# A change to a kernel

A Trainium2 kernel in raw Bass. Each change is traced through the code before it is run; then its result is given, and at the end why.

## The inputs

From the reference program:

~~~python
kernel_name = 'mk_decoder_postln_d1_seqx_r4_9bbc1a'
~~~

The reference program's inputs, by name, type and shape:

~~~text
x: float32 [8, 256, 512]
ctx_512: float32 [8, 256, 128]
L0_attn_Wq: float32 [512, 512]
L0_attn_Wk: float32 [512, 128]
L0_attn_Wv: float32 [512, 128]
L0_attn_Wo: float32 [512, 512]
L0_xattn_Wq: float32 [512, 512]
L0_xattn_Wkv_expand: float32 [1024, 128]
L0_xattn_Wout: float32 [512, 512]
L0_ffn_amp_w: float32 [512, 512]
L0_ffn_amp_b: float32 [512]
L0_ffn_ph_w: float32 [512, 512]
L0_ffn_ph_b: float32 [512]
L0_ffn_ent_w: float32 [2, 512, 2048]
L0_ffn_ent_b: float32 [2, 2048]
L0_ffn_ent_pw: float32 [2, 2048, 512]
L0_ffn_ent_pb: float32 [2, 512]
L0_ffn_path_w: float32 [2, 2, 512, 512]
L0_ffn_path_b: float32 [2, 2, 512]
L0_ffn_phase: float32 [2, 2, 512]
L0_ffn_ln3_g: float32 [2, 512]
L0_ffn_ln3_b: float32 [2, 512]
L0_ffn_ln4_g: float32 [2, 512]
L0_ffn_ln4_b: float32 [2, 512]
~~~

## The kernel

This version passes the check below. Parts that the changes do not touch are left out, as marked.

~~~python
from contextlib import ExitStack
import concourse.bass as bass
from concourse import mybir
F32 = mybir.dt.float32
F32R = mybir.dt.float32r
BF16 = mybir.dt.bfloat16
ALU = mybir.AluOpType
ACT = mybir.ActivationFunctionType
AX = mybir.AxisListType
P = 128
B, S, D = 8, 256, 512
L = 128
NH, HD = 16, 32
NKV = 4
KT = D // P
TT = S // P
# ... lines 17 to 22 left out
NB = B * S // (BT * P)
# ... lines 24 to 30 left out
KV = NKV * HD
# ... lines 32 to 41 left out
class Plan:
# ... lines 43 to 49 left out
    def after(self, it=0):
# ... lines 51 to 65 left out
        bank, k = self.at[name]
# ... lines 67 to 86 left out
def wait_alone(eng, sem, value, s_passed):
    eng.wait_ge(sem, value)
    eng.sem_inc(s_passed, 1)
# ... lines 90 to 95 left out
def build(nc, A):
    with ExitStack() as whole:
        def sem(name):
            return whole.enter_context(nc.semaphore(name))
        def sb(ctx, name, shape, dt=F32):
            return ctx.enter_context(nc.sbuf_tensor(name, shape, dt))
        banks = [whole.enter_context(nc.psum_tensor(f"bank{i}", [P, 512], F32)) for i in range(8)]
# ... lines 103 to 107 left out
        s_const, s_passed = sem("s_const"), sem("s_passed")
        with ExitStack() as ctx:
            attention_phase(nc, ctx, sb, sem, A, banks, zone, zone_raw, xb0, ident, s_const, s_passed)
        with ExitStack() as ctx:
            ffn_phase(nc, ctx, sb, sem, A, banks, zone, xb0, ident, s_passed)
class Turn:
    def __init__(self, before, own, after, base, r=None, stride=0):
        self.before, self.own, self.after = before, own, after
        self.base, self.r, self.stride = base, r, stride
        self.par = base % 2
        self.unit, self.units = 0, 0
    def lin(self, per, off=0):
        const = per * self.base + off
        return const if self.r is None else self.r * (per * self.stride) + const
    def groups(self, first, per=1, off=0):
        return self.lin(per * NG, per * (first + 1) + off)
    def steps(self):
        return NG if self.own else 2
    def copied_by_scalar(self):
        return (0,) if self.own == "self" else (0, 1)
    def scored(self, i):
        return self.own is not None
    def turned(self, i):
        return i > 0 if self.before is None else (self.own is not None or i == 0)
    def closed(self, i):
        return i > 1 if self.before is None else (self.own is not None or i < 2)
    def group_kind(self, i):
        return self.own if i >= 0 else self.before
    def fillers(self, i):
        own, after = self.own, self.after
# ... lines 138 to 170 stand in the diff
        n = self.unit
        for j, slot in enumerate(out):
            told = []
            for name in slot:
                if name != U:
                    told.append(name)
                    continue
                told.append(("fu", n))
                row = {1: n // 4 * 2 + 3, 3: n // 4 * 2 + 4}.get(n % 4, NL * ET)
                if row < NL * ET:
                    told.append(("sp", row))
                n += 1
            out[j] = told
        self.units = n - self.unit
        return out[i]
    def products(self):
        return [item for i in range(self.steps()) for item in self.fillers(i) if item[0] not in NO_PRODUCT]
NO_PRODUCT = ("sp", "gs")
PROLOGUE = [("sk", 0), ("sq", 0), ("sq", 1)]
SPLIT = ("sk", "sq", "ck", "cq", "x1t")
STACKED = ("sk", "sq", "ck", "cq")
P_BANKS = (3, 4)
T_BANKS, O_BANK = (5, 6), 7
class Products:
    def __init__(self, full, drained, s_hi):
        self.full, self.drained, self.s_hi = full, drained, s_hi
# ... lines 197 to 220 left out
    def tile(self, t, name, banks):
        return banks[P_BANKS[self.bank(t, name)]]
# ... lines 223 to 238 left out
def attention_phase(nc, ctx, sb, sem, A, banks, zone, zone_raw, acc, ident, s_const, s_passed):
# ... lines 240 to 244 left out
    xT_raw = raw[:, 1, :, :].rearrange("p z (k s) -> p (z k) s", s=S)
# ... lines 246 to 249 left out
    xT = sb(ctx, "xT", [P, 2, 2, KT, S], F32R)
    ctx_raw = sb(ctx, "ctx_raw", [P, S])
    ctxT = sb(ctx, "ctxT", [P, 2, S], F32R)
    stage = sb(ctx, "stage", [P, HG, 2, S], F32R)
    kstage = sb(ctx, "kstage", [P, 2, 2 * S], F32R)
    K3 = 3 * HD
    q3 = sb(ctx, "q3", [P, NG, HG, S], F32R)
    k3 = sb(ctx, "k3", [P, NG // 2, HG, 2, S], F32R)
    sv = sb(ctx, "sv", [P, 2, TT, KV])
    bias_sums = [bias_sum[:, :], sv[:, :, :, :].rearrange("p b t k -> p (b t k)")]
    cv = sb(ctx, "cv", [P, TT, D])
    PW = S // 2 + S
    UNITS = "ABC"
# ... lines 263 to 268 left out
    rT = sb(ctx, "rT", [P, 2, S])
    o32 = sb(ctx, "o32", [P, 2, S])
    oT = sb(ctx, "oT", [P, 2, 2, NG, S], F32R)
# ... lines 272 to 277 left out
    mask = sb(ctx, "mask", [P, S])
# ... lines 279 to 285 left out
    s_pb, s_pbm, s_pbst = sem("s_pb"), sem("s_pbm"), sem("s_pbst")
# ... lines 287 to 296 left out
    s_O, s_rT, s_o = sem("s_O"), sem("s_rT"), sem("s_o")
# ... lines 298 to 300 left out
    pr = Products([sem("s1_full0"), sem("s1_full1")], [sem("s1_drained0"), sem("s1_drained1")], sem("s1_hi"))
# ... lines 302 to 314 left out
    for ts in ([first], selfs, [last_self], [first_cross], *([t] for t in crosses), [last_cross], [flush]):
        for t in ts:
            if len(ts) == 2:
                t.r, t.rounds, t.stride = 0, ROUNDS, 2
            t.unit = unit_at
            t.fillers(0)
            unit_at += t.units
            for i in range(t.steps()):
                unit_turn.update({name[1]: t for name in t.fillers(i) if name[0] == "fu"})
        pr.turn(ts)
    assert unit_at == 2 * ET * NL
    def every_turn(eng, body):
        body(first)
        with eng.Fori(0, ROUNDS) as r:
            for t in selfs:
                t.r = r
                body(t)
        body(last_self)
        body(first_cross)
        for t in crosses:
            body(t)
        body(last_cross)
        body(flush)
    U = len(UNITS)
    raw_at, w_raw = 0, {}
    tiles = zone[:, :].rearrange("p (k h z d) -> p k h z d", k=4, h=2, z=2)
    gates = zone[:, :].rearrange("p (h c) -> p h c", h=2)
    for n, width in (("w_k", KT * KV), ("w_q", KT * D), ("w_v", KT * KV), ("w_o", KT * D)):
        w_raw[n] = zone_raw[:, raw_at:raw_at + width]
        raw_at += width
# ... lines 345 to 355 stand in the diff
                   for c in range(0, w_raw[n].shape[1], D)]
    CROSS_PIECES = [("w_ckv", 0, OFF_CKV)] + [("w_cq", c, OFF_CQ + c * D) for c in range(KT)] + [("w_ckv", 1, OFF_CKV + D)] + \
                   [("w_cout", c, OFF_COUT + c * D) for c in range(KT)]
    KEYS, QUERIES, VALUES, OUTPUTS = 1, 1 + KT, 2 + KT, 2 + 2 * KT
    C_KEYS, C_QUERIES, C_VALUES, C_OUTPUTS = OUTPUTS + 1, OUTPUTS + 1 + KT, OUTPUTS + 2 + KT, OUTPUTS + 2 + 2 * KT
    def split_at(t, i, early):
# ... lines 362 to 369 stand in the diff
    with nc.Block() as block:
        @block.sync
        def _(q):
            xT_of = A["xT"].rearrange("(k p) (b s) -> b p k s", p=P, b=B)
            ctx_of = A["ctxT"].rearrange("p (b s) -> b p s", b=B)
            x_of, x1_of, x2_of = (A[n].rearrange("b (t p) d -> b p t d", p=P) for n in ("x", "x1", "x2"))
            def load_weights(n):
                k = w_raw[n].shape[1] // A[n].shape[1]
                q.dma_start(w_raw[n].rearrange("p (k n) -> p k n", k=k), A[n].rearrange("(k p) n -> p k n", p=P)).then_inc(s_wraw[n], 16)
            def load_piece(n):
                name, k, _ = CROSS_PIECES[n]
                if n >= PARKED + 2:
                    wait_alone(q, s_wlo, OUTPUTS + n - 2 + 1, s_passed)
                src = A[name][:, k * D:(k + 1) * D] if name == "w_ckv" else A[name][k * P:(k + 1) * P, :]
                home, s_home, _ = piece_home(n)
                q.dma_start(home, src).then_inc(s_home, 16)
            def load_row(row):
                if row >= RR:
                    wait_alone(q, s_flo, row - RR + 1, s_passed)
                    wait_alone(q, s_fb, row - RR + 1, s_passed)
                l, kt = divmod(row, ET)
                for z, n in enumerate(("ent_wT", "ent_pw")):
                    q.dma_start(raw[:, row % RR, z, :], A[n][l, kt * P:(kt + 1) * P, :]).then_inc(s_fraw[row % RR], 16)
            def load_gate(g):
                if g < GR:
                    wait_alone(q, s_flo, NL * ET, s_passed)
# ... lines 396 to 423 left out
            def store(t):
                wait_alone(q, s_norm, t.lin(TT), s_passed)
                to = x1_of[t.lin(1, -1)] if t.before == "self" else x2_of[t.lin(1, -1 - B)]
                q.dma_start(to, xres[:, :, :]).then_inc(s_xo, 16)
                wait_alone(q, s_xo, t.lin(16), s_passed)
            def stack_q(t, name, n):
# ... lines 430 to 432 left out
                if n.base > 0:
                    wait_alone(q, s_S, n.lin(U * NG, U * (i + 1 - NG)), s_passed)
                for row, part in enumerate((0, 1, 0)):
                    q.dma_start(q3[row:K3:3, i, :, :].bitcast(F32), stage[:, i, part, :].bitcast(F32)).then_inc(s_qst[i], 16)
            def stack_k(t, name, n):
                kind, i = name
                pr.wait_drained(q, t, name)
                q.sem_inc(s_passed, 1)
                if kind == "sk" and n.base > 1:
                    wait_alone(q, s_S, n.lin(U * NG, -U * NG), s_passed)
                if kind == "ck":
                    wait_alone(q, s_S, n.lin(U * NG, U * (2 * i + 2 - NG)), s_passed)
                for row, part in enumerate((0, 0, 1)):
                    rows = slice(row, K3, 3)
                    if kind == "sk":
                        q.dma_start(k3[rows, n.par, :, 1, :].bitcast(F32), kstage[:, part, 0:S].bitcast(F32)).then_inc(s_kst, 16)
                    else:
                        q.dma_start(k3[rows, i, :, :, :].rearrange("p j g s -> p j (g s)").bitcast(F32), kstage[:, part, :].bitcast(F32)).then_inc(s_kst, 16)
            def next_turn(t):
                return Turn(None, None, None, t.base + 1, t.r, t.stride)
            def stack(t, name):
                n = t if name[0] in ("sq", "cq") and name[1] >= 2 else next_turn(t)
                if name[0] in ("sk", "ck"):
                    stack_k(t, name, n)
                elif name[0] in ("sq", "cq"):
                    stack_q(t, name, n)
            for name in PROLOGUE:
                stack(pro, name)
            def body(t):
                if t is first:
# ... lines 463 to 469 stand in the diff
                        pr.wait_full(q, last_self, ("x1t", TT - 1))
                        q.sem_inc(s_passed, 1)
                    else:
                        wait_alone(q, s_wlo, C_OUTPUTS, s_passed)
                    q.dma_start(x1b[:, :, :], x1_of[t.lin(1, 1 - B)]).then_inc(s_x1, 16)
                if t.own == "cross" and t.after == "cross":
                    wait_alone(q, s_cs, t.lin(1, 1 - B), s_passed)
                    q.dma_start(ctx_raw[:, :], ctx_of[t.lin(1, 1 - B)]).then_inc(s_ctx, 16)
                def between(i):
                    if i == 0 and t.after == "self" and t is not first:
                        wait_alone(q, s_xs, t.lin(1, 1), s_passed)
                        q.dma_start(xT_raw, xT_of[t.lin(1, 1)]).then_inc(s_xT, 16)
                    if i == 0 and t.before:
                        src = x_of[t.lin(1, -1)] if t.before == "self" else x1_of[t.lin(1, -1 - B)]
                        q.dma_start(xres[:, :, :], src).then_inc(s_x, 16)
                    if i == 0 and t is first:
                        load_weights("w_o")
                        q.dma_start(ctx_raw[:, :], ctx_of[0]).then_inc(s_ctx, 16)
                        q.dma_start(eb[:, :].rearrange("p (l k) -> p l k", l=NL), A["ent_b"].rearrange("l p k -> p l k")).then_inc(s_eb, 16)
                        wait_alone(q, s_mod, MOD_LINKS, s_passed)
                        q.dma_start(A["mod"].rearrange("(n p) -> n p", p=P), wave16).then_inc(s_modst, 16)
                    if i == 1 and t is first:
                        wait_alone(q, s_modst, 16, s_passed)
# ... lines 493 to 511 stand in the diff
                    if t is first_cross and i in (1, 2):
                        if i == 1:
                            pr.wait_full(q, t, ("x1t", TT - 1))
                            q.sem_inc(s_passed, 1)
                        load_piece(PARKED + 2 * i - 2)
                        load_piece(PARKED + 2 * i - 1)
                    if t in crosses[:-1] and i == 2:
                        pr.wait_full(q, t, ("x1t", TT - 1))
                        q.sem_inc(s_passed, 1)
                        q.dma_start(x1b[:, :, :], x1_of[t.lin(1, 2 - B)]).then_inc(s_x1, 16)
                    if t is last_cross and i == 0:
                        for g in range(GR):
                            load_gate(g)
                    if t is last_cross and i == 1:
                        for m in range(KT):
                            wait_alone(q, s_fd[m], 16 * NL, s_passed)
                        q.dma_start(acc[:, :, :], A["x2"].rearrange("(n b) (t p) d -> n p (b t) d", p=P, b=BT // TT)[0]).then_inc(s_xb0, 16)
                for i in range(t.steps()):
                    for name in t.fillers(i):
                        if name[0] == "sp":
                            if name[1] == 0:
                                store_path(t)
                                wait_alone(q, s_pst, 16 * B, s_passed)
                            if name[1] + RR - 1 < NL * ET:
                                load_row(name[1] + RR - 1)
                        elif name[0] == "gs":
# ... lines 538 to 547 left out
                if t.before:
# ... lines 549 to 551 left out
        def _(g):
# ... lines 553 to 558 left out
            g.affine_select(out=mask[:, P:S], in_=mask[:, P:S], compare_op=ALU.is_ge, fill=MASKED, base=0,
# ... lines 560 to 571 left out
            def body(t):
                def copies(i):
                    n = t.groups(i)
# ... lines 575 to 577 left out
                def split_output(i):
                    n = t.groups(i)
                    wait_alone(g, s_o, n, s_passed)
                    par = t.par if i >= 0 else 1 - t.par
                    split(oT[:, par, 0, i % NG, :], oT[:, par, 1, i % NG, :], o32[:, i % 2, :], s_oh, s_os, n)
                def split_x():
                    wait_alone(g, s_xT, t.lin(16, 32), s_passed)
                    split(xT[:, 1 - t.par, 0, :, :], xT[:, 1 - t.par, 1, :, :], xT_raw, s_xh, s_xs, t.lin(1, 1), parts=KT)
                def split_ctx():
                    if t.own == "cross":
                        pr.wait_full(g, t, ("cv", TT - 1))
# ... lines 589 to 613 left out
                    if t is first:
                        g.wait_ge(s_modb, 16)
                    for w in range(NP):
                        for c in halves:
                            ins = g.tensor_tensor(pair[:, w, c], pair[:, w, c], modb[:, NP * t.par + w, c], ALU.mult)
                    ins.then_inc(s_pm, 1)
                    wait_alone(g, s_pm, t.lin(1, 1), s_passed)
                    for c in halves:
                        ins = g.tensor_tensor(pair[:, 0, c], pair[:, 0, c], pair[:, 1, c], ALU.add)
                    ins.then_inc(s_pc, 1)
                def path_bias(l):
                    g.wait_ge(s_pb, 16)
                    for n in range(NP * l, NP * (l + 1)):
                        for c in halves:
                            ins = g.tensor_tensor(acc[:, n, c], acc[:, n, c], modb[:, n, c], ALU.mult)
                    ins.then_inc(s_pbm, 1)
                    g.wait_ge(s_pbm, 2 * l + 1)
                    for c in halves:
                        ins = g.tensor_tensor(acc[:, NP * l, c], acc[:, NP * l, c], acc[:, NP * l + 1, c], ALU.add)
                    ins.then_inc(s_pbm, 1)
                for i in range(t.steps()):
                    if t.turned(i):
                        copies(i - 1)
                    if t.closed(i):
                        split_output(i - 2)
                    if t.own == "self" and i == (2 if t is last_self else 3):
# ... lines 640 to 645 stand in the diff
                        elif name[0] == "sp":
# ... lines 647 to 654 stand in the diff
        @block.scalar
        def _(s):
            def weights(first, last):
                for n in range(first, last):
                    if n < OUTPUTS:
                        name, off, src = SELF_PIECES[n]
                        s.wait_ge(s_wraw[name], 16)
                    else:
                        m = n - OUTPUTS
                        off, (src, s_home, value) = CROSS_PIECES[m][2], piece_home(m)
                        s.wait_ge(s_home, value)
                    s.activation(W[:, 0, off:off + D], src, ACT.Copy).then_inc(s_whi, 1)
            def hi(t, name, out, scale=1.0):
                pr.wait_full(s, t, name)
                src = pr.tile(t, name, banks)[:, 0:512 if len(out.shape) == 3 else out.shape[1]]
                if len(out.shape) == 3:
                    src = src.rearrange("p (k s) -> p k s", k=KT)
                s.activation(out, src, ACT.Copy, scale=scale).then_inc(pr.s_hi, 1)
            def values(t, name, out):
                pr.wait_full(s, t, name)
                pr.drain(t, name, s.activation(out, pr.tile(t, name, banks)[:, 0:out.shape[1]], ACT.Copy))
            def projection(t, name):
                kind, i = name
                if kind in ("sq", "cq"):
                    uses = t.lin(LOADS, LOADS if i < 2 else 0)
                    if t.base > 0 or (i < 2 and t.base == 0):
                        s.wait_ge(s_qst[i], uses)
                    hi(t, name, stage[:, i, 0, :], SCALE)
                elif kind == "sk":
                    if t.base >= 0:
                        s.wait_ge(s_kst, t.lin(LOADS, LOADS))
                    hi(t, name, kstage[:, 0, 0:S])
                elif kind == "ck":
                    s.wait_ge(s_kst, t.lin(2 * LOADS, LOADS * (B + i) - 2 * LOADS * (B - 1)))
                    hi(t, name, kstage[:, 0, :])
                elif kind == "x1t":
                    hi(t, name, xT[:, 1 - t.par, 0, :, i * P:(i + 1) * P])
                elif kind == "sv":
                    values(t, name, sv[:, t.par, i, :])
                elif kind == "cv":
                    values(t, name, cv[:, i, :])
                elif kind == "sp":
                    row_hi(i)
                elif kind == "gs":
# ... lines 699 to 701 left out
                    s.activation(gates[:, 0, i * D:(i + 1) * D], gate_raw[:, i % GR, :], ACT.Copy).then_inc(s_ghi, 1)
            def row_hi(row):
                if row == 0:
                    s.wait_ge(s_wlo, OUTPUTS)
                if row == 2:
                    s.wait_ge(s_wlo, OUTPUTS + PARKED)
# ... lines 708 to 712 left out
                s.activation(tiles[:, row % 4, 0, :, :], raw[:, row % RR, :, :], ACT.Copy).then_inc(s_fhi, 1)
# ... lines 714 to 716 left out
            s.activation(xT[:, 0, 0, :, :], xT_raw, ACT.Copy).then_inc(s_x0, 1)
            weights(0, QUERIES)
            for name in PROLOGUE:
                projection(pro, name)
            weights(QUERIES, VALUES)
            def body(t):
                def step(i):
                    def exponentials(u):
                        if t.turned(i):
                            s.wait_ge(s_T, t.groups(i - 2, U, u + 1))
                        s.wait_ge(s_max, t.groups(i - 1, U, u + 1))
                        heads = range(HG) if u == 0 else range(2 * (u - 1), 2 * u)
                        width, qt = (P, 0) if u == 0 else (S, 1)
                        for c, j in enumerate(heads):
                            ins = s.activation(prob[:, u, c * width:(c + 1) * width], banks[u][:, c * width:(c + 1) * width], ACT.Exp,
                                               scale=-1.0, bias=nmax[:, i % 2, qt, j:j + 1], accum_out=den[:, i % 2, qt, j:j + 1])
                        ins.then_inc(s_exp, 1)
                    def copy(u):
                        s.wait_ge(s_T, t.groups(i - 2, U, u + 1))
                        bank = banks[T_BANKS[(U * (i - 1) + u) % 2]]
                        if u == 0:
                            if t.closed(i):
                                s.wait_ge(s_O, t.groups(i - 2))
                            out, src = probT[:, :, 0:P], bank[:, :].rearrange("p (j q) -> p j q", j=HG)
                        else:
                            out, src = probT[:, 2 * (u - 1):2 * u, P:PW], bank[:, :].rearrange("p (j q) -> p j q", j=2)
                        s.activation(out, src, ACT.Copy).then_inc(s_cp[u], 1)
                    for u in range(U):
                        if u in t.copied_by_scalar() and t.turned(i):
# ... lines 746 to 751 stand in the diff
                    for name in t.fillers(i):
                        projection(t, name)
                    if t is first_cross and i == 2:
                        pr.wait_full(s, t, ("wo", TT - 1))
                    weights(*split_at(t, i, False))
            every_turn(s, body)
        @block.vector
        def _(v):
            def weights(first, last):
                for n in range(first, last):
                    if n < OUTPUTS:
                        _, off, src = SELF_PIECES[n]
                    else:
                        off, src = CROSS_PIECES[n - OUTPUTS][2], piece_home(n - OUTPUTS)[0]
                    v.wait_ge(s_whi, n + 1)
                    v.tensor_tensor(W[:, 1, off:off + D], src, W[:, 0, off:off + D].bitcast(F32), ALU.subtract).then_inc(s_wlo, 1)
            def lo(t, name, hi, out, scale=1.0):
                pr.wait_hi(v, t, name)
                src = pr.tile(t, name, banks)[:, 0:512 if len(out.shape) == 3 else out.shape[1]]
                if len(out.shape) == 3:
                    src = src.rearrange("p (k s) -> p k s", k=KT)
                pr.drain(t, name, v.scalar_tensor_tensor(out, src, scale, hi.bitcast(F32), ALU.mult, ALU.subtract))
            def projection(t, name):
                kind, i = name
                if kind in ("sq", "cq"):
                    lo(t, name, stage[:, i, 0, :], stage[:, i, 1, :], SCALE)
                elif kind == "sk":
                    lo(t, name, kstage[:, 0, 0:S], kstage[:, 1, 0:S])
                elif kind == "ck":
                    lo(t, name, kstage[:, 0, :], kstage[:, 1, :])
                elif kind == "x1t":
                    x1T = xT[:, 1 - t.par, :, :, i * P:(i + 1) * P]
                    lo(t, name, x1T[:, 0, :, :], x1T[:, 1, :, :])
                elif kind == "sp":
# ... lines 786 to 800 left out
            def add_unit(t, name):
# ... lines 802 to 804 left out
                if chunk == 0:
# ... lines 806 to 809 left out
                    ins = v.tensor_copy(acc[:, m, :], pr.tile(t, name, banks)[:, :])
                else:
                    pr.wait_drained(v, unit_turn[n - KT], ("fu", n - KT))
                    ins = v.tensor_tensor(acc[:, m, :], pr.tile(t, name, banks)[:, :], acc[:, m, :], ALU.add)
# ... lines 814 to 826 left out
                link(v.scalar_tensor_tensor(wave16, turns16, -c, wave16, ALU.mult, ALU.add))
            link(v.tensor_scalar(wave16, wave16, PI / 4, 3.1415925, ALU.add, ALU.min))
            link(v.tensor_scalar(wave16, wave16, -3.1415925, None, ALU.max))
            v.wait_ge(s_sin, 1)
            link(v.tensor_scalar(wave16, wave16, 2 ** 0.5, None, ALU.mult))
            v.wait_ge(s_x0, 1)
            v.tensor_tensor(xT[:, 0, 1, :, :], xT_raw, xT[:, 0, 0, :, :].bitcast(F32), ALU.subtract).then_inc(s_xs, 1)
            weights(0, QUERIES)
            for name in PROLOGUE:
                projection(pro, name)
            weights(QUERIES, VALUES)
            def body(t):
                def maxima(i, u):
                    wait_alone(v, s_S, t.groups(i - 1, U, u + 1), s_passed)
                    width, qt = (P, 0) if u == 0 else (S, 1)
                    for c, j in enumerate(range(HG) if u == 0 else range(2 * (u - 1), 2 * u)):
                        scored = banks[u][:, c * width:(c + 1) * width]
                        ins = v.tensor_tensor_reduce(scored, scored, mask[:, S - width:S], scale=-1.0, scalar=3e38, op0=ALU.add, op1=ALU.min,
                                                     accum_out=nmax[:, i % 2, qt, j:j + 1])
                    ins.then_inc(s_max, 1)
                def probT_tile(i, u):
                    v.wait_ge(s_T, t.groups(i - 1, U, u + 1))
                    bank = banks[T_BANKS[(U * i + u) % 2]]
                    v.tensor_copy(probT[:, 2 * (u - 1):2 * u, P:PW], bank[:, :].rearrange("p (j q) -> p j q", j=2)).then_inc(s_cp[u], 1)
                def reciprocals(i):
                    v.wait_ge(s_exp, t.groups(i, U))
# ... lines 853 to 861 stand in the diff
                    v.tensor_tensor(o32[:, i % 2, :], bank[:, 0:S], rT[:, i % 2, :], ALU.mult).then_inc(s_o, 1)
                def step(i):
                    for u in range(U):
                        if t.scored(i):
# ... lines 866 to 872 stand in the diff
                def add_and_measure(name):
                    kind, i = name
                    n = t.lin(TT, i + 1 - TT)
                    pr.wait_full(v, t, name)
                    v.wait_ge(s_x, t.lin(16))
                    ins = v.tensor_tensor(xres[:, i, :], pr.tile(t, name, banks)[:, :], xres[:, i, :], ALU.add)
                    pr.drain(t, name, ins)
                    pr.wait_drained(v, t, name)
                    v.bn_stats(stats[:, i, :], xres[:, i, :]).then_inc(s_bn, 1)
                    wait_alone(v, s_bn, n, s_passed)
                    v.bn_aggr(mv[:, i, :], stats[:, i, :]).then_inc(s_agg, 1)
                    return n, i
# ... lines 885 to 894 stand in the diff
                                normalise(*ready)
# ... lines 896 to 902 stand in the diff
            v.wait_ge(s_norm, B * 2 * TT)
        @block.tensor
        def _(t_):
            def feature_major(t, name, w, src, kts, at=0):
                pr.wait_free(t_, t, name)
                pr.filled(t, name, split_products(t_, pr.tile(t, name, banks)[:, 0:S], w, src, kts))
            def token_major(t, name, src, w, kts, width):
                pr.wait_free(t_, t, name)
                pr.filled(t, name, split_products(t_, pr.tile(t, name, banks)[:, 0:width], src, w, kts))
            def weight(off, h, row, first_, n):
                return W[:, h, off + row * D + first_:off + row * D + first_ + n]
            def project_out(t, name, off):
                kind, i = name
                par = 1 - t.par
                pr.wait_free(t_, t, name)
                if i == 0:
                    t_.wait_ge(s_os, t.lin(NG))
                pr.filled(t, name, split_products(t_, pr.tile(t, name, banks)[:, :], lambda h, c: oT[:, par, h, c, i * P:(i + 1) * P],
                                                  lambda h, c: weight(off, h, c, 0, D), range(KT)))
            def fused(t, name):
                n = name[1]
                chunk, m = n // KT, n % KT
                row, cols = 2 * chunk, slice(m * P, (m + 1) * P)
                starts = chunk % (ET // 2) == 0
                pr.wait_free(t_, t, name)
                t_.wait_ge(s_flo, row + 2)
                bank = pr.tile(t, name, banks)
# ... lines 930 to 934 left out
            def projection(t, name):
                kind, i = name
                tok, own, nxt = slice(i * P, (i + 1) * P), t.par, 1 - t.par
                if kind == "sk":
                    t_.wait_ge(s_xs, t.lin(1, 2))
                    feature_major(t, name, lambda h, c: W[:, h, OFF_K + c * KV:OFF_K + (c + 1) * KV], lambda h, c: xT[:, nxt, h, c, :], range(KT))
                elif kind == "sv":
                    token_major(t, name, lambda h, c: xT[:, own, h, c, tok], lambda h, c: W[:, h, OFF_V + c * KV:OFF_V + (c + 1) * KV], range(KT), KV)
                elif kind in ("sq", "cq"):
                    par, off = nxt if i < 2 else own, OFF_Q if kind == "sq" else OFF_CQ
                    if kind == "cq" and i == 0:
                        for u in range(TT):
                            pr.wait_drained(t_, t, ("x1t", u))
                    feature_major(t, name, lambda h, c: weight(off, h, c, i * P, P), lambda h, c: xT[:, par, h, c, :], range(KT))
                elif kind == "ck":
# ... lines 950 to 952 left out
                    for g in (0, 1):
                        ins = split_products(t_, pr.tile(t, name, banks)[:, g * S:(g + 1) * S], lambda h, c: weight(OFF_CKV, h, 0, (2 * i + g) * P, P),
                                             lambda h, c: ctxT[:, h, :], [0], first=g == 0)
                    pr.filled(t, name, ins)
                elif kind == "cv":
# ... lines 958 to 960 left out
                elif kind == "wo":
                    project_out(t, name, OFF_WO)
                elif kind == "wout":
                    project_out(t, name, OFF_COUT)
                elif kind == "x1t":
# ... lines 966 to 968 left out
                    for c in range(KT):
                        ins = t_.transpose(pr.tile(t, name, banks)[:, c * P:(c + 1) * P], x1b[:, i, c * P:(c + 1) * P], ident[:, :])
                    pr.filled(t, name, ins)
            t_.wait_ge(s_xs, 1)
            for name in PROLOGUE:
                t_.wait_ge(s_wlo, KEYS if name[0] == "sk" else QUERIES)
                projection(pro, name)
            t_.wait_ge(s_wlo, VALUES)
            t_.wait_ge(s_const, 5)
            def body(t):
# ... lines 979 to 989 left out
                def scores(i, u, kh, qh):
                    bank = banks[u]
                    if t.turned(i):
                        t_.wait_ge(s_exp, t.groups(i - 2, U, u + 1))
                    width, at = (P, 0) if u == 0 else (S, P)
# ... lines 995 to 998 left out
                def transposes(i, u):
                    t_.wait_ge(s_exp, t.groups(i - 1, U, u + 1))
                    if u == 2:
                        t_.wait_ge(s_cp[0], t.groups(i))
                    elif t.before or i > 0:
                        t_.wait_ge(s_cp[u + 1], t.groups(i - 1))
                    bank = banks[T_BANKS[(U * i + u) % 2]]
# ... lines 1006 to 1008 left out
                def outputs(i):
                    n = t.groups(i)
                    bank = banks[O_BANK]
# ... lines 1012 to 1014 left out
                    for u in range(U):
                        t_.wait_ge(s_cp[u], n)
                    if t.before or i > 0:
                        t_.wait_ge(s_o, t.groups(i - 1))
                    if i == 0:
                        for u in range(TT):
                            pr.wait_drained(t_, t, ("sv" if own == "self" else "cv", u))
                    for kt in range(2):
                        for j in range(HG):
                            v_ = cv[:, kt, HD * (HG * g + j):HD * (HG * g + j + 1)] if own == "cross" else sv[:, par, kt, HD * j:HD * (j + 1)]
                            t_.matmul(bank[HD * j:HD * (j + 1), kt * P:S], v_, probT[:, j, kt * S:S + kt * P],
                                      start=kt == 0, stop=kt == 1, skip_group_check=True)
                    t_.wait_ge(s_wide, n)
                    for qt in range(TT):
                        ins = t_.transpose(bank[:, S + qt * P:S + (qt + 1) * P], rwide[:, i % 2, qt, :], ident[:, :])
                    ins.then_inc(s_O, 1)
                for i in range(t.steps()):
                    if t.scored(i):
                        kh, qh = stacked(i)
                    for u in range(U):
# ... lines 1035 to 1038 left out
                        if u == 0 and t.closed(i):
                            outputs(i - 2)
                    for name in t.fillers(i):
                        if t is last_self and name in (("ck", 0), ("cq", 0)):
                            t_.wait_ge(s_wlo, C_KEYS if name[0] == "ck" else C_QUERIES)
                        if t is first_cross and name == ("cv", 0):
                            t_.wait_ge(s_wlo, C_VALUES)
                        if name in (("wo", 0), ("wout", 0)):
                            t_.wait_ge(s_wlo, OUTPUTS if name[0] == "wo" else C_OUTPUTS)
# ... lines 1048 to 1065 left out
def ffn_phase(nc, ctx, sb, sem, A, banks, zone, xb0, ident, s_passed):
# ... lines 1067 to 1096 left out
    s_id, s_whi, s_wlo = sem("s3_id"), sem("s3_whi"), sem("s3_wlo")
# ... lines 1098 to 1125 left out
    for b in range(NB):
        plans.append(ring(plans[-1].after(), ffn_order(b == NB - 1)))
# ... lines 1128 to 1136 left out
    with nc.Block() as block:
# ... lines 1138 to 1218 left out
        def _(s):
            s.preload_act_table_set("silu_and_others")
            s.wait_ge(s_c, 4)
            def stage_hi(n):
# ... lines 1223 to 1225 left out
                for c in range(KT):
                    at = (n * KT + c) * D
                    s.activation(W[:, 0, at:at + D], stage_raw[n][:, c, :], ACT.Copy).then_inc(s_whi, 1)
            def x2T_hi(k, i):
                k.wait_full(("xt", i))
                bank = banks[k.plan.bank(("xt", i))][:, :].rearrange("p (k s) -> p k s", k=KT)
                s.activation(xT[:, 0, :, i * P:(i + 1) * P], bank, ACT.Copy).then_inc(s_hi, 1)
            def gates(k, block):
# ... lines 1234 to 1236 left out
                for m in range(KT):
# ... lines 1238 to 1241 left out
                    k.drain(("ph", m), s.activation(wave[:, m % 2, :], banks[k.plan.bank(("ph", m))][:, :], ACT.Tanh, bias=cols[:, KT + m:KT + m + 1]))
# ... lines 1243 to 1247 left out
                    k.drain(("amp", m), s.activation(amp[:, m % 2, :], banks[k.plan.bank(("amp", m))][:, :], ACT.Tanh, bias=half_ampb[:, m:m + 1], scale=0.5))
                    s.wait_ge(s_h0, n)
                    s.activation(hT[:, 0, m, :], wave[:, m % 2, :], ACT.Copy, scale=SQRT_HALF).then_inc(s_h0hi, 1)
# ... lines 1251 to 1258 left out
            s.wait_ge(s_wlo, 2 * NL * KT)
            def body(b, plan, last):
                k = Banks(s, plan, 0)
                def hT_of(u):
# ... lines 1263 to 1265 left out
                    bank = banks[plan.bank(("tr", u))]
# ... lines 1267 to 1272 left out
                    s.activation(hT[:, 0, :, i * P:(i + 1) * P], ht[:, u % HT, :, :], ACT.Copy).then_inc(s_hhi, 1)
# ... lines 1274 to 1282 left out
        def _(v):
            def x2T_lo(k, i, n):
                v.wait_ge(s_hi, n)
                bank = banks[k.plan.bank(("xt", i))][:, :].rearrange("p (k s) -> p k s", k=KT)
# ... lines 1287 to 1294 left out
            def stage_lo(n):
                for c in range(KT):
                    at = (n * KT + c) * D
                    v.wait_ge(s_whi, n * KT + c + 1)
                    v.tensor_tensor(W[:, 1, at:at + D], stage_raw[n][:, c, :], W[:, 0, at:at + D].bitcast(F32), ALU.subtract).then_inc(s_wlo, 1)
# ... lines 1300 to 1304 left out
            for m in range(KT):
# ... lines 1306 to 1308 left out
                if m == 1:
                    v.wait_ge(s_sums, 16 * (NL + 1))
                    for l in range(NL):
                        k.wait_full(("eb", l))
                        k.drain(("eb", l), v.tensor_tensor(bias[:, 2 * l, :], banks[plan_pro.bank(("eb", l))][:, :], ent_bias[:, l, :], ALU.add))
# ... lines 1314 to 1316 left out
            v.wait_ge(s_wlo, 2 * NL * KT)
            for l in range(NL):
                k.wait_drained(("eb", l))
            def body(b, plan, last):
# ... lines 1321 to 1326 left out
                def normalise(u, s_done):
                    i = u % BT
                    v.wait_ge(s_rstd, b * LN + number[u])
                    v.tensor_scalar(y[:, i, :], y[:, i, :], mv[:, i, 0:1], rstd[:, i, 1:2], ALU.subtract, ALU.mult).then_inc(s_done, 1)
                def unit(u):
# ... lines 1332 to 1335 left out
                    k.drain(("mm", u), v.tensor_tensor(y[:, i, :], banks[plan.bank(("mm", u))][:, :], bias[:, s_, :], ALU.add))
                    if u >= 1:
                        normalise(u - 1, s_norm)
# ... lines 1339 to 1356 left out
                normalise(UN, s_fin)
                normalise(UN - 1, s_norm)
                finish(2)
                normalise(UN + 1, s_fin)
# ... lines 1361 to 1363 left out
                normalise(UN + 2, s_fin)
                if not last:
                    h0(k, b + 1, 1)
                normalise(UN + 3, s_fin)
# ... lines 1368 to 1372 left out
        def _(t):
            def x2T(k, i, b):
                k.wait_free(("xt", i))
                for c in range(KT):
                    ins = t.transpose(banks[k.plan.bank(("xt", i))][:, c * P:(c + 1) * P], xb[b % 2][:, i, c * P:(c + 1) * P], ident[:, :])
                k.filled(("xt", i), ins)
            def gate(k, name, m):
                k.wait_free((name, m))
                k.filled((name, m), gate_products(t, banks[k.plan.bank((name, m))], gate_w, xT, name, m))
# ... lines 1382 to 1386 left out
            for m in range(KT):
                for name in ("ph", "amp"):
                    gate(k, name, m)
                if m == 1:
                    t.wait_ge(s_c, 4)
                    t.wait_ge(s_sums, 16 * (NL + 1))
                    for l in range(NL):
                        k.wait_free(("eb", l))
                        k.filled(("eb", l), t.matmul(banks[plan_pro.bank(("eb", l))][:, :], ones[:, :], sums[:, l, :], start=True, stop=True))
            def body(b, plan, last):
                k = Banks(t, plan, 0)
                def mm(u, cs):
                    s_, i = divmod(u, BT)
                    off = (OFF_ENT, OFF_PATH)[s_ % 2][s_ // 2]
                    if cs[0] == 0:
                        k.wait_free(("mm", u))
                        if b == 0:
                            t.wait_ge(s_wlo, KT * (s_ + 1))
                    ins = split_products(t, banks[plan.bank(("mm", u))][:, :], lambda h, c: hT[:, h, c, i * P:(i + 1) * P],
# ... lines 1406 to 1408 left out
                def transpose_norm(u):
                    t.wait_ge(s_norm, b * UN + (u + 1))
                    k.wait_free(("tr", u))
                    for c in range(KT):
                        ins = t.transpose(banks[plan.bank(("tr", u))][:, c * P:(c + 1) * P], y[:, u % BT, c * P:(c + 1) * P], ident[:, :])
# ... lines 1414 to 1436 left out
def layout(inputs):
# ... lines 1438 to 1444 left out
    wo = a["attn_Wo"].reshape(NKV, NH // NKV, HD, D).transpose(1, 0, 2, 3).reshape(D, D)
    col = lambda v: v.reshape(-1, P).T
    g3, b3, g4, b4 = (a[f"ffn_{n}"] for n in ("ln3_g", "ln3_b", "ln4_g", "ln4_b"))
    return {
        "x": x,
        "xT": c(x.reshape(B * S, D).T),
        "ctxT": c(a["ctx_512"].reshape(B * S, L).T),
# ... lines 1452 to 1454 left out
        "w_o": c(wo),
# ... lines 1456 to 1470 left out
def kernel(**inputs):
# ... lines 1472 to 1476 left out
    A["out"] = nc.dram_tensor("out", (B, S, D), F32, kind="ExternalOutput").ap()
    for n, shape in (("x1", (B, S, D)), ("x2", (B, S, D)), ("fd", (NL, 2, P, KT + 1, D)), ("mod", (NL * NP * D,))):
# ... lines 1479 to 1482 left out
~~~

## The check

Each version is built for the chip and then run in the instruction-level simulator with its race detector on. The run must end, and the outputs must be finite and agree with the reference within bounds. A version can fail by a data race, a semaphore race, a deadlock, NaN or inf, wrong values, a read of memory that it has not written, or a refusal by the build. The simulator fills memory that was never written with NaN and refuses most reads of bytes that still belong to an earlier tile. The race detector takes semaphore waits and drains, with what follows from them, as order. Queue order serves between TensorE's matmuls and transposes, except in the row-tile case below; on another engine it does not order a compute instruction's write after an earlier compute instruction's read, whatever the distance. It also counts as data races, when nothing orders them, two engines on one PSUM bank and 32-partition quadrant, reads included; two matmuls from different row tiles of one tiling mode into one bank and quadrant; and two Pool instructions in which different Q7 cores both read or both write the same 16 partitions, the cores being counted from each operand's start partition. A wait on an engine's compute instruction covers its earlier compute instructions. Most reads of SBUF or PSUM bytes last written under another tensor's name are refused, padding included.

## Change 1, to the kernel above

~~~diff
--- before.py
+++ after.py
@@ -138,33 +138,34 @@
         wo = {"self": "wo", "cross": "wout", None: None}[self.before]
         U, out = ("fu", None), [[], [], [], []]
         if own == "self":
-            out[0] += [("sv", 0), ("sq", 2)]
-            out[1] += [("sv", 1), ("sq", 3)]
+            out[0] += [("sv", 0), ("sq", 2), ("sv", 1)]
+            out[1] += [("sq", 3)]
+            if wo:
+                out[1] += [(wo, 0)]
             if after == "self":
+                out[2] += [("sk", 0), ("sq", 0)]
                 if wo:
-                    out[2] += [(wo, 0)]
                     out[3] += [(wo, 1)]
-                out[2] += [("sk", 0), ("sq", 0)]
                 out[3] += [("sq", 1)]
             else:
                 out[1] += [("x1t", 0), ("x1t", 1)]
-                out[2] += [("wo", 0), ("ck", 0), ("cq", 0), ("sp", 0), ("sp", 1)]
+                out[2] += [("ck", 0), ("cq", 0), ("sp", 0), ("sp", 1)]
                 out[3] += [("wo", 1), ("cq", 1), ("ck", 1), ("sp", 2)]
         elif own == "cross" and after:
             out[0] += [U, U, ("cq", 2), U]
             if wo == "wo":
-                out[1] += [U, ("cq", 3), U, ("cv", 0), ("cv", 1), ("x1t", 0), ("x1t", 1), U, ("wo", 0)]
-                out[2] += [U, ("ck", 0), U, ("cq", 0), ("wo", 1)]
+                out[1] += [U, ("cq", 3), U, ("wo", 0), ("cv", 0), ("cv", 1), ("x1t", 0), U, ("x1t", 1)]
+                out[2] += [U, ("wo", 1), ("ck", 0), U, ("cq", 0)]
                 out[3] += [U, U, ("cq", 1), ("ck", 1)]
             else:
                 out[1] += [U, ("cq", 3), U, ("cv", 0), ("cv", 1), ("x1t", 0), ("x1t", 1)]
                 out[2] += [U, ("wout", 0), ("ck", 0), U, ("cq", 0)]
                 out[3] += [U, ("wout", 1), U, ("cq", 1), ("ck", 1)]
         elif own == "cross":
-            out[0] += [("cq", 2)]
-            out[1] += [("cq", 3), ("cv", 0), ("cv", 1), ("gs", 0), ("gs", 1)]
-            out[2] += [("wout", 0), ("gs", 2), ("gs", 3)]
-            out[3] += [("wout", 1), ("gs", 4), ("gs", 5)]
+            out[0] += [("cq", 2), ("cq", 3)]
+            out[1] += [("cv", 0), ("cv", 1), ("wout", 0), ("gs", 0), ("gs", 1)]
+            out[2] += [("wout", 1), ("gs", 2), ("gs", 3)]
+            out[3] += [("gs", 4), ("gs", 5)]
         else:
             out[0] += [("gs", 6), ("gs", 7)]
             out[1] += [("wout", 0), ("wout", 1)]
@@ -345,11 +346,12 @@
     s_wraw = {n: sem(f"s_raw_{n}") for n in w_raw}
     PARKED = 2 + KT
     parked = zone_raw[:, 2 * 4 * D:2 * 4 * D + PARKED * D].rearrange("p (n d) -> p n d", n=PARKED)
+    PARKING = [2, 3, 0, 1, 4, 5]
     modb = zone_raw[:, 3 * 4 * D:4 * 4 * D].rearrange("p (n d) -> p n d", n=NL * NP)
     s_wring = [sem(f"s_wring{i}") for i in range(PARKED + 2)]
     def piece_home(n):
         if n < PARKED:
-            return parked[:, n, :], s_wring[n], 16
+            return parked[:, PARKING[n], :], s_wring[n], 16
         return x1b[:, n % 2, :], s_wring[PARKED + n % 2], 16 * ((n - PARKED) // 2 + 1)
     s_whi, s_wlo = sem("s_whi"), sem("s_wlo")
     SELF_PIECES = [(n, off + c, w_raw[n][:, c:c + D]) for n, off in (("w_k", OFF_K), ("w_q", OFF_Q), ("w_v", OFF_V), ("w_o", OFF_WO))
@@ -362,8 +364,7 @@
         if t is first and i >= 2 and not early:
             return VALUES + 2 * (i - 2), VALUES + 2 * (i - 1)
         if t is last_self:
-            return {(0, False): (OUTPUTS, C_KEYS), (1, False): (C_KEYS, C_KEYS + 2), (2, True): (C_KEYS + 2, C_QUERIES),
-                    (3, True): (C_QUERIES, C_VALUES)}.get((i, early), (0, 0))
+            return {(0, False): (OUTPUTS, C_KEYS), (1, False): (C_KEYS, C_QUERIES), (2, False): (C_QUERIES, C_VALUES)}.get((i, early), (0, 0))
         if t is first_cross and i >= 2 and not early:
             return C_VALUES + 2 * (i - 2), C_VALUES + 2 * (i - 1)
         return 0, 0
@@ -463,7 +464,9 @@
                     wait_alone(q, s_xs, 1, s_passed)
                     q.dma_start(xT_raw, xT_of[1]).then_inc(s_xT, 16)
                 if t is last_self:
-                    load_piece(0)
+                    wait_alone(q, s_wlo, OUTPUTS, s_passed)
+                    load_piece(2)
+                    load_piece(3)
                     q.dma_start(x1b[:, :, :], x1_of[0]).then_inc(s_x1, 16)
                 if t in (first_cross, crosses[0]):
                     if t is first_cross:
@@ -493,19 +496,20 @@
                         q.dma_start(modb, A["mod"].partition_broadcast(P).rearrange("p (n d) -> p n d", d=D)).then_inc(s_modb, 16)
                         q.dma_start(pair, A["path_w"][0][0]).then_inc(s_pw, 16)
                     if i == 2 and t is first:
+                        load_piece(0)
+                        load_piece(1)
                         q.dma_start(acc[:, :, :], A["path_b"].rearrange("l w d -> (l w d)").partition_broadcast(P).rearrange("p (n d) -> p n d", d=D)).then_inc(s_pb, 16)
                     if i == 1 and t.own == "self" and t.after == "self" and t is not first:
                         load_path(t)
                     if t is last_self and i == 0:
                         load_path(t)
-                        for n in range(1, 4):
-                            load_piece(n)
+                        wait_alone(q, s_pbm, 2, s_passed)
+                        load_piece(4)
+                        load_piece(5)
                     if t is last_self and i == 1:
                         for l in range(NL):
                             wait_alone(q, s_pbm, 2 * l + 2, s_passed)
                             q.dma_start(A["fd"][l, 1][:, KT, :], acc[:, NP * l, :]).then_inc(s_pbst, 16)
-                        for n in range(4, PARKED):
-                            load_piece(n)
                         wait_alone(q, s_xs, B, s_passed)
                         for row in range(RR - 1):
                             load_row(row)
@@ -640,6 +644,8 @@
                         path()
                     if t is last_self and i < NL:
                         path_bias(i)
+                    if i == 1 and t.after == "self":
+                        split_x()
                     for name in t.fillers(i):
                         if name[0] in ("wo", "wout"):
                             rstd_of(name)
@@ -647,8 +653,6 @@
                             row_lo(name[1])
                         elif name[0] == "gs":
                             gate_lo(name[1])
-                    if i == 1 and t.after == "self":
-                        split_x()
                     if i == 1 and t.after == "cross":
                         split_ctx()
             every_turn(g, body)
@@ -746,6 +750,12 @@
                             copy(u)
                         if t.scored(i):
                             exponentials(u)
+                        if u == 0 and t.closed(i):
+                            n = t.groups(i - 2)
+                            s.wait_ge(s_O, n)
+                            if t.before or i > 2:
+                                s.wait_ge(s_o, t.groups(i - 3))
+                            s.activation(rT[:, i % 2, :], banks[O_BANK][:, S:2 * S], ACT.Copy).then_inc(s_rT, 1)
                 for i in range(t.steps()):
                     step(i)
                     weights(*split_at(t, i, True))
@@ -853,9 +863,7 @@
                     v.reciprocal(rden[:, i % 2, :, :], den[:, i % 2, :, :]).then_inc(s_rden, 1)
                 def output(i):
                     n = t.groups(i)
-                    v.wait_ge(s_O, n)
                     bank = banks[O_BANK]
-                    v.tensor_copy(rT[:, i % 2, :], bank[:, S:2 * S]).then_inc(s_rT, 1)
                     v.wait_ge(s_rT, n)
                     if t.before or i >= 2:
                         v.wait_ge(s_os, t.groups(i - 2))
@@ -866,7 +874,7 @@
                             maxima(i, u)
                         if u == 0 and t.turned(i):
                             reciprocals(i - 1)
-                        if u == 0 and t.closed(i):
+                        if u == 1 and t.closed(i):
                             output(i - 2)
                         if u not in t.copied_by_scalar() and t.turned(i):
                             probT_tile(i - 1, u)
@@ -885,10 +893,13 @@
                 def normalise(n, i):
                     v.wait_ge(s_rstd, n)
                     v.tensor_scalar(xres[:, i, :], xres[:, i, :], mv[:, i, 0:1], rstd[:, i, 1:2], ALU.subtract, ALU.mult).then_inc(s_norm, 1)
+                ready = None
                 for i in range(t.steps()):
                     step(i)
+                    if ready:
+                        normalise(*ready)
+                        ready = None
                     weights(*split_at(t, i, True))
-                    ready = None
                     for name in t.fillers(i):
                         if name[0] in ("wo", "wout"):
                             if ready:
@@ -896,7 +907,7 @@
                             ready = add_and_measure(name)
                         elif name[0] != "gs":
                             projection(t, name)
-                    if ready:
+                    if ready and i == t.steps() - 1:
                         normalise(*ready)
                     weights(*split_at(t, i, False))
             every_turn(v, body)
~~~

### Trace

1. Hunks in order.
 - `fillers`: `sv 1` moves to step 0, and `wo 0`/`wout 0` move to step 1. `cq 3` of the last cross moves to step 0. `wo 1` of the first cross leads its list more closely.
 - `PARKING` permutes the six parked pieces over `zone_raw` slots.
 - `split_at`: last_self converts pieces 10, then 11..14, then 15 after steps 0, 1, 2.
 - Sync: pieces 2,3 load at the start of last_self after `s_wlo >= OUTPUTS`, pieces 0,1 in the first turn, and 4,5 after `s_pbm >= 2`.
 - Pool: `split_x()` moves ahead of the filler loop.
 - Scalar takes over the `rT` copy from bank 7 with `s_rT`; vector loses that copy and its `s_O` wait.
 - Vector `output(i - 2)` moves from u == 0 to u == 1, and `normalise` is deferred to the next step.

2. Filler counts. A middle self turn had sv0 sq2 | sv1 sq3 | wo0 sk0 sq0 | wo1 sq1, nine products. It is now sv0 sq2 sv1 | sq3 wo0 | sk0 sq0 | wo1 sq1, still nine. First-cross step 1 holds nine names before and after, with three U's each. The `("fu", n)` numbering and its `sp` rows keep their sequence. Totals per turn are unchanged, so bank parity over the two-turn `Fori` body is unchanged.

3. Does `wo 0` in step 1 ask too early? `project_out` waits `t_.wait_ge(s_os, t.lin(NG))`, for turn 3 the value 12. Group -1 is the twelfth group. Tensor runs `outputs(-1)` at u == 0 of step 1, before fillers. Scalar then copies rT, vector runs `output(-1)` at u == 1, and Pool runs `split_output(-1)` in step 1 before its fillers. None of these needs the filler. `s_x >= t.lin(16)` comes from sync's `between(0)`, where the xres load stands ahead of the new `s_pbm` wait. No cycle.

4. `sv 1` in step 0 writes `sv[:, t.par, 1, :]`, the same parity buffer as `sv 0`. The last readers are the outputs of turn t-2, which precede on tensor the product whose full count scalar awaits. In the first turn `t_.wait_ge(s_wlo, VALUES)` covers the weights.
 For the last cross, `cq 3` in step 0 stacks q3 slot 3 after `s_S >= U*NG*base`, all scores of the previous turn, already issued. `cv` remains in step 1 behind tensor's `outputs(-1)`, its last reader.

5. Parking. With D = 512 the raw weights are w_k 0..D, w_q D..5D, w_v 5D..6D, w_o 6D..10D. Slots are 8D..14D; modb is 12D..16D.
 - Pieces 0,1 take slots 2,3 (10D..12D), clear of w_o and modb. The old code filled slots 2,3 right after `load_path` and ahead of `path()` in last_self, so `pair` cannot sit there in code that passes. The definitions of `pair` and `wave16` are left out. The `mod` store has been awaited through `s_modst` before `between(2)`.
 - Pieces 2,3 take slots 0,1 (8D..10D), the last half of w_o. `s_wlo >= 10` is met after vector's final subtract from w_o, and each subtract waits for scalar's `s_whi`. Ordered.
 - Pieces 4,5 take slots 4,5 = modb rows 0,1. Their last readers are `path()` at par 0 (turn 6) and `path_bias(0)`. `s_pbm` reaches 2 only after that; last_self has base 7, par 1, whose `path()` reads modb rows 2,3 at 14D..16D. Clear.

6. Can sync's `s_pbm >= 2` wait in `between(0)` hang? Pool in step 0 does `copies(-1)`, `split_output(-2)`, then `path_bias(0)`. These need vector and tensor work of step 0, whose q/k stacks were made earlier. Sync has already issued the step's x load. `s_pb` was loaded in the first turn. It advances.

7. Does the earlier weight conversion overwrite a live matrix? Pieces 11..14 are converted after step 1 fillers. Scalar has by then waited for full on `sq 3` and `sv 1`, the last uses of self Q and V. `wo` lives on into first_cross, but the old schedule wrote these pieces ahead of `wo 0` as well, so their columns cannot be those of w_o. The offsets are left out, yet piece 15 moves only from before step 3 fillers to after step 2 fillers, with no projection between. Tensor's `cq 0` in step 2 wants `s_wlo >= 15`, reached after step 1. `row_hi(2)` in step 3 wants 16, reached after step 2. No cycle.

8. Scalar rT. Step i waits `s_O >= groups(i-2)`, then copies columns S:2S to `rT[:, i % 2, :]`. Vector waits `s_rT` at the same n and reads slot (i-2) % 2, the same slot. WAR: the slot was read by group i-4's multiply; `s_o >= groups(i-3)` covers it. First turn: i=2 has no wait and a fresh slot; i=3 waits 1. Turn 1, i=0 waits lin(4,-2) = 2, met in step 3 of turn 0. Flush step 1 closes group -1 likewise. The operands are legal: fp32 PSUM in, SBUF out, on ScalarE.

9. Is bank 7 now touched by two engines at once? The Trainium skill's PSUM page counts a ScalarE read against a VectorE read of one bank and quadrant as a collision. Vector reads columns 0:S only after `s_rT` n. Scalar's next read waits the next `s_O`, and tensor's `outputs` waits `s_o >= groups(i - 1)` before writing. The chain tensor, scalar, vector, tensor is closed.

10. Does vector miss its removed `s_O` wait? `probT_tile(i-1, 1)` overwrites probT read by `outputs(i-2)`. At u == 1, `output(i - 2)` stands before `probT_tile`, and its `s_rT` implies `s_O`. In cross turns scalar copies u 0 and 1 after waiting `s_O` in `copy(0)`, and vector's u == 2 follows u == 1. rden reuse at step i rests on `output(i-3)` from step i-1: still before it.

11. Deadlock among the new waits. Vector at u == 1 first runs `maxima(i, 1)`, needing scores(i,1). Tensor reaches them after `outputs(i-2)`, which needs `s_cp` of group i-2, `s_wide` and `s_o` of i-3, all from step i-1. Scalar's rT waits follow exponentials(0), which needs only `maxima(i, 0)`. Tensor's transposes(i-1,2) needs `s_cp[0]`, already issued by scalar ahead of rT. Acyclic.

12. `split_x` before fillers: `s_xT` comes from sync's `between(0)`, in the first turn from the load at the head of sync's `body`. The write to `xT[:, 1-par]` follows Pool's `split_output(-1)`, which chains through `s_o` and `s_rT` to tensor after the previous turn's `sq 3` and `sv 1`. In the first turn buffer 1 is unread. Placing it first avoids holding `sk 0` behind `rstd_of`.

13. Deferred `normalise`: self turn sets ready at step 1 and spends it after step(2); step 3 ends with `i == t.steps() - 1`. Last cross sets ready at 1 and 2 and spends it at 2 and 3. Flush has both in step 1: the first is spent inside the loop, the second at the end. Every row is normalised before `store` waits `t.lin(TT)`, and nothing inside a filler waits `s_norm`.

14. Weighing: no fault found. The riskiest new access is scalar's read of bank 7 and write of rT, closed by `v.wait_ge(s_rT, n)` together with `s.wait_ge(s_o, t.groups(i - 3))`. Next is the early load of pieces 0,1 into 10D..12D, where some tensor homes are left out. The forecast is a pass.

Verdict before the run: it passes the check (chance of passing: 84 in 100).

### Result

The version passed the check. It also gave the right result on a Trainium2 chip.

## Why change 1 passed

A near version failed with a data race:

~~~text
RaceCondition: Single-core race (core 0)
WRITE(cv) without proper synchronization with prior op READ(cv) which is PE instruction #3799, but this WRITE is only synchronized with PE instructions through #3787.
Prior Instruction I-9463 :  PE Matmult wait:S[s_o]>=59 out=[dt.float32@bank7_set:[[512, 32], [1, 256]]] in=[dt.float32@probT_set:[[1536, 128], [1, 256]], dt.float32@cv_set+384:[[1024, 128], [1, 32]]] start_tensor_calc=True stop_tensor_calc=False tile_size=(128, 32) tile_position=(0, 0) 
[cut]
~~~

From that version to this one:

~~~diff
--- before.py
+++ after.py
@@ -163,6 +163,6 @@
                 out[3] += [U, ("wout", 1), U, ("cq", 1), ("ck", 1)]
         elif own == "cross":
-            out[0] += [("cq", 2), ("cq", 3), ("cv", 0), ("cv", 1)]
-            out[1] += [("wout", 0), ("gs", 0), ("gs", 1)]
+            out[0] += [("cq", 2), ("cq", 3)]
+            out[1] += [("cv", 0), ("cv", 1), ("wout", 0), ("gs", 0), ("gs", 1)]
             out[2] += [("wout", 1), ("gs", 2), ("gs", 3)]
             out[3] += [("gs", 4), ("gs", 5)]
~~~

The closest place is `cv` in the last cross turn. The change moves `("cq", 3)` to step 0 but keeps `out[1] += [("cv", 0), ("cv", 1), ("wout", 0), ...]`. The single buffer `cv` still holds the previous turn's values until `outputs(-1)`, which tensor issues in step 1 at `if u == 0 and t.closed(i): outputs(i - 2)`, ahead of the step's fillers. Scalar's `values` calls `pr.wait_full` before it writes `cv`. A wait on the `cv` product covers the earlier tensor reads, by the rule stated with the check.

The near version put both `cv` items in `out[0]`, behind `outputs(-2)` only. Its message fits exactly. With NG = 4 and base 15, `t.groups(-1)` is 60 and the wait for group -2 is `s_o` >= 59. `cv_set+384` is `HD * HG * g` = 32 * 4 * 3, group 3, j = 0. The 256-wide output with start set is kt = 0. So #3799 belongs to `outputs(-1)`, while the write was ordered only through #3787. Scalar as the writer is likely: the message names only the WRITE, and `values` is the printed code that writes `cv`.

The scalar `rT` copy holds too: vector waits `s_rT`, scalar waits `s_o >= t.groups(i - 3)`, and tensor waits `s_o` before it rewrites bank 7.

The trace in hindsight. The forecast was right. Step 4 decided it: "`cv` remains in step 1 behind tensor's `outputs(-1)`, its last reader" is the order that the near version broke, though step 14 ranked bank 7 as riskier.

Step 11 is false in "exponentials(0), which needs only `maxima(i, 0)`". When `t.turned(i)` holds it also waits `s_T` >= `t.groups(i - 2, U, 1)`, unit 0 of group i-1. `copy(0)` has already met that same wait, so no cycle follows. Step 1 is too general in "`wo 0`/`wout 0` move to step 1": the diff does so for the self turns and the last cross, while the middle crosses keep `("wout", 0)` in step 2 and the first cross and the flush already had theirs in step 1.

Step 5 inferred the home of `pair`, step 7 the offsets in `W`, and steps 10 and 13 rested on left-out Pool lines. The pass settles those doubts for the simulator's run, and the right result on the chip agrees.

To carry over. When a filler that rewrites a single-buffered operand moves between steps of a software pipeline, find the step in which the previous turn's last group still reads it, and check that the product awaited by the writer is issued after that read.
